# A change to a kernel

A Trainium2 kernel in raw Bass. Each change is traced through the code before it is run; then its result is given, and at the end why.

## The inputs

The reference program's inputs, by name, type and shape:

~~~text
L0_attn_x: float32 [4, 512, 256]
L0_attn_Wqkv: float32 [256, 768]
L0_attn_Wproj: float32 [256, 256]
L0_attn_lambda_q1: float32 [8]
L0_attn_lambda_k1: float32 [8]
L0_attn_lambda_q2: float32 [8]
L0_attn_lambda_k2: float32 [8]
L0_ffn_W1: float32 [8, 256, 512]
L0_ffn_b1: float32 [8, 512]
L0_ffn_W2: float32 [8, 512, 512]
L0_ffn_b2: float32 [8, 512]
L0_ffn_W3: float32 [8, 512, 256]
L0_ffn_b3: float32 [8, 256]
L0_ffn_Wg: float32 [256, 8]
L0_ffn_bg: float32 [8]
~~~

## The kernel

This version passes the check below. Parts that the changes do not touch are left out, as marked.

~~~python
import math
from contextlib import ExitStack
import numpy as np
import concourse.bass as bass
from concourse import mybir
ALU = mybir.AluOpType
ACT = mybir.ActivationFunctionType
F32 = mybir.dt.float32
BF16 = mybir.dt.bfloat16
I32 = mybir.dt.int32
X = mybir.AxisListType.X
P = 128
EPS = 1e-5
NEG = -1e30
class Steps:
    def __init__(self, eng, sem):
        self.eng, self.sem, self.n, self.before = eng, sem, 0, 0
    def done(self, ins):
        ins.then_inc(self.sem, 1)
        self.n += 1
    def wait(self):
        self.eng.wait_ge(self.sem, self.before + self.n)
    def then_wait(self, ins):
        self.done(ins)
        self.wait()
def build(nc, x, Wqkv, Wproj, lq1, lk1, lq2, lk2, W1, b1, W2, b2, W3, b3, Wg, bg, out):
    B, T, D = x.shape
    NE, _, H = W1.shape
    N = B * T
    TT = N // P
    KB = T // P
    NH, HD, VD = 16, 8, 16
    KC = D // P
    HC = H // P
    HG = NH // 4
    GROUPS = 6
    STACK = GROUPS * HD
    MAX_AT = P - 3
    NT = (2 * N) // P + NE - 1
    UNITS = B * HG * 2
# ... lines 41 to 53 left out
    with ExitStack() as ctx:
        def sb(name, shape, dt):
            return ctx.enter_context(nc.sbuf_tensor(name, shape, dt))
        def sem(name):
            return ctx.enter_context(nc.semaphore(name))
        bank = [ctx.enter_context(nc.psum_tensor(f"bank{k}", [P, 512], F32)) for k in range(8)]
# ... lines 60 to 67 left out
        q_ring = big[:, q_at:q_at + q_words].bitcast(BF16).rearrange("p (r h n) -> p r h n", r=4, h=4)
# ... lines 69 to 77 left out
        xnT = in_big(2 * KC * T).rearrange("p (r k n) -> p r k n", r=2, k=KC)
        wqk = in_big(KC * 2 * D).rearrange("p (k n) -> p k n", k=KC)
        wvg = in_big(KC * (D + NE)).rearrange("p (k n) -> p k n", k=KC)
        rest = in_big(2 * T).rearrange("p (r n) -> p r n", r=2)
        parts = in_big(2 * 3 * T, BF16).rearrange("p (r c n) -> p r c n", r=2, c=3)
# ... lines 83 to 89 left out
        logits, eq, oh1, oh2, lg2, pos = route
# ... lines 91 to 96 left out
        bgb = in_big(NE)
# ... lines 98 to 110 left out
        lam_in = in_big(4 * HD).rearrange("p (a d) -> p a d", a=4)
        lam_pr = in_big(2 * HD).rearrange("p (a d) -> p a d", a=2)
        lam_d = in_big(2)
# ... lines 114 to 131 left out
        identb = sb("identb", [P, P], BF16)
        causal = sb("causal", [P, P], BF16)
# ... lines 134 to 139 left out
        k_ring = shared[:, 0:half].bitcast(BF16).rearrange("p (r j n) -> p r j n", r=4, j=2)
# ... lines 141 to 152 left out
        mT = sb("mT", [12, 2, T], BF16)
# ... lines 154 to 160 left out
        ssq_b = ssq[:, 1:].rearrange("p (b g) t s h -> p b (g t s h)", b=B)
        rms = sb("rms", [P, B, HG * KB * 4], F32)
# ... lines 163 to 171 left out
        x_in = [sem(f"x_in{b}") for b in range(B)]
        w_in = sem("w_in")
# ... lines 174 to 181 left out
        part0 = sem("part0")
        rest_ready = sem("rest_ready")
        part1 = sem("part1")
        part2 = sem("part2")
        stacked = [sem("stacked0"), sem("stacked1")]
        vg_ps = sem("vg_ps")
        v_copied = sem("v_copied")
        lg_ready = sem("lg_ready")
        rt = sem("rt")
# ... lines 191 to 195 left out
        lam_ready = sem("lam_ready")
# ... lines 197 to 206 left out
        unit_in = [sem(f"unit_in{r}") for r in range(4)]
        max_rows = [sem(f"max_rows{r}") for r in range(4)]
        s_ps = sem("s_ps")
        s_read = sem("s_read")
        mx_step = sem("mx_step")
        mp_ready = sem("mp_ready")
        st_ps = sem("st_ps")
        exp_done = sem("exp_done")
# ... lines 215 to 218 left out
        at_step = sem("at_step")
        ep = sem("ep")
        ssq_ready = sem("ssq_ready")
        rms_ready = sem("rms_ready")
        dn_ready = [sem("dn_ready0"), sem("dn_ready1")]
# ... lines 224 to 245 left out
        ssq_done = sem("ssq_done")
# ... lines 247 to 249 left out
        dT = (outT, dT_b)
        xv = x.rearrange("b (k p) d -> b p k d", p=P)
        outv = out.rearrange("b (k p) d -> b p k d", p=P)
        def groups_of(width):
            gs = []
            for t in range(KB):
                heads = min(4, 512 // width(t))
                gs += [(t, h, heads, width(t)) for h in range(0, 4, heads)]
            return gs
        A_GROUPS = groups_of(lambda t: P * (t + 1))
# ... lines 260 to 268 stand in the diff
        NS = NG + 1
# ... lines 270 to 275 stand in the diff
            return g if g < M_AT else g + 1
        B_LAST = [max(n for n, g in enumerate(B_GROUPS) if g[0] == kb) for kb in range(KB)]
        def unit_loop(eng, body):
            with eng.Fori(0, UNITS // 4 - 1) as i:
                for r in range(4):
                    body(i, r, False)
            for r in range(4):
                body(UNITS // 4 - 1, r, True)
# ... lines 284 to 288 left out
        def scale_pair(eng, b, k):
            d = d_all[:, 1 + b * HG // 2 + k].rearrange("p t s (h e) -> p (t s h) e", e=VD)
            return eng.tensor_tensor(d, d, rinv[:, b, k * 8 * KB:(k + 1) * 8 * KB].unsqueeze(2).to_broadcast(
                [P, 8 * KB, VD]), ALU.mult)
# ... lines 293 to 302 left out
        W_IN = 16 * (3 + 1 + 4 + 3 + 1)
# ... lines 304 to 309 left out
        def _(sp):
            for b in range(B):
                sp.dma_start(x_all[:, b * KB:(b + 1) * KB, :], xv[b]).then_inc(x_in[b], 16)
                if b == 0:
                    wq = Wqkv.rearrange("(k p) n -> p k n", p=P)
                    sp.dma_start(wqk, wq[:, :, 0:2 * D]).then_inc(w_in, 16)
                    sp.dma_start(wvg[:, :, 0:D], wq[:, :, 2 * D:3 * D]).then_inc(w_in, 16)
                    sp.dma_start(wvg[:, :, D:D + NE], Wg.rearrange("(k p) n -> p k n", p=P)
                                 ).then_inc(w_in, 16)
            def load(i, r):
                if not (isinstance(i, int) and 4 * i + r < 3):
                    sp.wait_ge(exp_done, NS * (4 * i + r - 2) + 3)
                def heads(stack, s):
                    return row(stack[r % 2].rearrange("(g s j) d c n -> s g (d c) j n", s=2, j=2)[s],
                               2 * i + r // 2)
                for s in range(2):
                    rows = slice(STACK * s, STACK * (s + 1))
                    sp.dma_start(q_ring[rows, r, 2 * s:2 * s + 2, :], heads(q_stack, s)
                                 ).then_inc(unit_in[r], 16)
                    sp.dma_start(k_ring[rows, r, :, :], heads(k_stack, s)).then_inc(unit_in[r], 16)
            def put_max(i, r):
                sp.wait_ge(exp_done, NS * (4 * i + r) + M_AT + 1 + 3)
                sp.dma_start(q_ring[MAX_AT:P, r, :, :], mT[:, r % 2, :]).then_inc(max_rows[r], 16)
            n = 0
            for b in range(B):
                for f in range(4):
                    stack = (q_stack, k_stack)[f % 2][f // 2][b * NH:(b + 1) * NH]
                    stack = stack.rearrange("h d g n -> (h d) g n")
                    for c, ready in enumerate((part0, part1, part2)):
                        sp.wait_ge(ready, n + 1)
                        to = stack[:, (Q_IN, K_IN)[f % 2][c]]
                        sp.dma_start(to, parts[:, n % 2, c, :].unsqueeze(1).to_broadcast(list(to.shape))
                                     ).then_inc(stacked[n % 2], 16)
                    n += 1
                if b == 1:
                    sp.wait_ge(stacked[0], 16 * 3 * 4)
                    sp.wait_ge(stacked[1], 16 * 3 * 4)
                    sp.wait_ge(minus_in, 16 * 4)
# ... lines 348 to 359 stand in the diff
                if not (tail and r > 0):
                    load(i + (r + 3) // 4, (r + 3) % 4)
                if not (tail and r == 3):
                    put_max(i + (r + 1) // 4, (r + 1) % 4)
            unit_loop(sp, step)
            sp.wait_ge(exp_done, NS * (UNITS + 1) + 3)
            sp.wait_ge(pv_done, KB * UNITS + KB)
# ... lines 367 to 374 left out
            for b in range(B):
                sp.wait_ge(proj_read, KB * (b + 1))
                sp.dma_start(sums[b * T:(b + 1) * T].rearrange("(k p) d -> p k d", p=P),
# ... lines 378 to 380 left out
            sp.dma_start(out.rearrange("b (p t) d -> (b p) (t d)", p=P // B),
# ... lines 382 to 384 left out
        def _(pool):
# ... lines 386 to 413 left out
            pool.memset(q_ring[:, :, :, :], 0.0).then_inc(rings_set, 1)
            pool.memset(k_ring[:, :, :, :], 0.0).then_inc(rings_set, 1)
            pool.memset(vbuf[:, v_words:], 0.0).then_inc(rings_set, 1)
            pool.memset(v_all[:, :, :, :, VD:VW], 1.0).then_inc(rings_set, 1)
# ... lines 418 to 423 left out
            pool.wait_ge(w_in, W_IN)
# ... lines 425 to 427 left out
            for b in range(B):
                for f in range(4):
                    pool.wait_ge(part1, n + 1)
                    pool.tensor_tensor(parts[:, n % 2, 2, :], rest[:, n % 2, :], parts[:, n % 2, 1, :],
                                       ALU.subtract).then_inc(part2, 1)
                    n += 1
                if b == 0:
                    bs.then_wait(pool.tensor_copy(bias_p[nb, 0, :], bias_in[nb, :]))
                if b == 1:
                    bs.then_wait(pool.tensor_tensor(bias_r[nb, :], bias_in[nb, :], bias_p[nb, 0, :],
                                                    ALU.subtract))
                if b == 2:
                    bs.then_wait(pool.tensor_copy(bias_p[nb, 1, :], bias_r[nb, :]))
            pool.tensor_tensor(bias_p[nb, 2, :], bias_r[nb, :], bias_p[nb, 1, :], ALU.subtract
                               ).then_inc(bias_parts, 1)
            pool.wait_ge(v_copied, TT)
# ... lines 444 to 447 left out
            pool.wait_ge(rt, RT_STEPS)
            pr = Steps(pool, pool_step)
            def scatter_slots(i, r):
# ... lines 451 to 453 left out
                pool.sem_inc(pool_on, 1)
# ... lines 455 to 457 left out
            def difference(i, r):
                d = column(d_all, i + r // 2)[:, :, 1 - r // 2, :]
                pool.wait_ge(s_read, NS * (4 * i + r + 2) + O_AT + 1 + 3)
                pool.sem_inc(pool_on, 1)
                pool.tensor_tensor(d, a1[:, :, :].rearrange("p (t h) e -> p t (h e)", h=4),
                                   a2[:, :, :].rearrange("p (t h) e -> p t (h e)", h=4), ALU.add
                                   ).then_inc(diff_done, 1)
                pool.wait_ge(diff_done, 2 * i + r // 2 + 1)
                pool.sem_inc(pool_on, 1)
                pr.then_wait(pool.tensor_tensor(squares[:, :, :], d, d, ALU.mult))
                sq = squares[:, :, :].rearrange("p t (h e) -> p t h e", h=4)
                for n in (8, 4, 2):
                    pr.then_wait(pool.tensor_tensor(sq[:, :, :, 0:n], sq[:, :, :, 0:n], sq[:, :, :, n:2 * n],
                                                    ALU.add))
                pool.sem_inc(pool_on, 1)
                pool.tensor_tensor(column(ssq, i + r // 2)[:, :, 1 - r // 2, :].unsqueeze(3), sq[:, :, :, 0:1],
                                   sq[:, :, :, 1:2], ALU.add).then_inc(ssq_done, 1)
            STEPS_OF_4 = 4 * 2 + 2 * 4
            def step(i, r, tail):
                if r == 0:
                    pr.before, pr.n = STEPS_OF_4 * i, 0
                for kb in range(KB):
                    if kb == r % 2:
                        scatter_slots(i, r)
                    pool.wait_ge(exp_done, NS * (4 * i + r + 1) + b_place(B_LAST[kb]) + 1 + 3)
                    pool.sem_inc(pool_on, 1)
# ... lines 484 to 486 left out
                if r % 2 == 0:
                    difference(i, r)
                else:
                    if not (tail and r == 3):
                        pool.wait_ge(pv_done, KB * (4 * i + r))
                        g = 2 * i + (r + 1) // 2
                        pool.tensor_copy(v_unit[:, (r + 1) // 2 % 2, :, :, 0:VW], column(v_all, g)
                                         ).then_inc(v_ready, 1)
# ... lines 495 to 504 stand in the diff
            ix.done(pool.tensor_copy(token_i[:, :], slot_sb[:, :, 0]))
            def gather(i, q):
                pool.wait_ge(xT_ps, 2 * i + q + 1)
                ix.done(pool.tensor_copy(idx[:, q, :], column(token_i[:, :].unsqueeze(2), 2 * i + q)))
                ix.wait()
                pool.sem_inc(pool_on, 1)
# ... lines 511 to 513 left out
            def add_rows(i, q):
                ix.done(pool.tensor_copy(idx[:, 2, :], column(token_i[:, :].unsqueeze(2), 2 * i + q)))
                ix.wait()
                pool.wait_ge(y_ready, 2 * i + q + 1 + 2)
                pool.sem_inc(pool_on, 1)
                pool.indirect_dma_start(out=sums, out_offset=bass.IndirectOffsetOnAxis(
                    ap=idx[:, 2, :], axis=0), in_=ybuf[:, q, :], in_offset=None,
                    compute_op=ALU.add).then_inc(added, 16)
                pool.wait_ge(added, 16 * (2 * i + q) + 16)
                pool.sem_inc(rows_free, 1)
# ... lines 524 to 527 left out
            pool.wait_ge(sums_in, 16 * (B + 1))
# ... lines 529 to 539 left out
        def _(act):
            act.dma_start(bgb, bg.rearrange("(o n) -> o n", o=1).broadcast_to([P, NE])).then_inc(w_in, 16)
            for a, v in enumerate((lq1, lk1, lq2, lk2)):
                act.dma_start(lam_in[:, a, :], v.rearrange("(o n) -> o n", o=1).broadcast_to([P, HD])
                              ).then_inc(w_in, 16)
            for o, v in ((0, b1), (H, b2), (2 * H, b3)):
                act.dma_start(bias_in[0:NE, o:o + v.shape[1]], v).then_inc(w_in, 16)
            act.dma_start(wproj_sb[:, :, :], Wproj.rearrange("(k p) n -> p k n", p=P)).then_inc(w_in, 16)
            n = 0
            nv = 0
            def deviations(b):
                act.wait_ge(ve_ready, b + 1)
                act.activation(sd[:, b * KB:(b + 1) * KB], ve[:, b * KB:(b + 1) * KB], ACT.Sqrt
                               ).then_inc(sd_ready, 1)
            def copy_xnT(b):
                act.wait_ge(xnT_ps, b + 1)
                if b >= 2:
                    act.wait_ge(vg_ps, KB * (b - 1))
                for k in range(KC):
                    act.activation(xnT[:, b % 2, k, :], bank[k][:, :], ACT.Copy).then_inc(xnT_ready, 1)
# ... lines 560 to 562 left out
            for b in range(B):
                for f in range(4):
                    act.wait_ge(qk_ps, n + 1)
                    if n >= 2:
                        act.wait_ge(stacked[n % 2], 16 * 3 * (n // 2))
                    act.activation(parts[:, n % 2, 0, :], bank[2 + n % 2][:, :], ACT.Copy).then_inc(part0, 1)
                    n += 1
                if b + 1 < B:
                    copy_xnT(b + 1)
                for k in range(KB):
# ... lines 573 to 596 stand in the diff
            act.wait_ge(bias_saved, 16)
            act.wait_ge(slot_zero, 16)
            act.wait_ge(minus_in, 16 * 4)
            for k in range(2):
                act.wait_ge(stacked[k], 16 * 3 * 8)
            assert UNITS // 4 == NE == (NE - late_experts) * KC and HC % 2 == 0
            def load_weights(i, r):
# ... lines 604 to 610 left out
            def step(i, r, tail):
                load_weights(i, r)
                last = tail and r == 3
                for g, (kb, h0, heads, w) in enumerate(B_GROUPS):
                    n = b_place(g)
                    if n == M_AT + 1 and not last:
                        copy_mT(i + (r + 1) // 4, (r + 1) % 4)
                    if g == OUT_AT:
                        copy_outT(i, r)
                    act.wait_ge(st_ps, NS * (4 * i + r + 1) + n + 1)
                    if g == 0 or B_GROUPS[g - 1][0] != kb:
                        act.wait_ge(pv_done, KB * (4 * i + r) + kb + 1)
                    src = B_BANKS[n % 3][:, 0:w * heads].rearrange("p (h n) -> p h n", h=heads)
                    act.activation(pt[kb][:, h0:h0 + heads, :], src, ACT.Exp, scale=SCALE
# ... lines 625 to 640 stand in the diff
            act.sem_inc(h_ready[1], 2)
            def gelu(layer, i, q):
                act.wait_ge(l_ps[layer], 2 * i + q + 1)
                act.activation(hbuf[:, q, :], bank[q][:, :], ACT.Gelu).then_inc(h_ready[layer], 1)
            def rows_out(i, q):
                act.wait_ge(y_ps, 2 * i + q + 1)
                act.wait_ge(rows_free, 2 * i + q + 1)
                act.activation(ybuf[:, q, :], bank[6 + q][:, 0:D], ACT.Copy,
# ... lines 649 to 660 left out
        def _(dve):
            st = Steps(dve, ln)
            n = 0
            nv = 0
            def norm(b):
                dve.wait_ge(x_in[b], 16)
                t0, t1 = b * KB, (b + 1) * KB
                for t in range(t0, t1):
                    st.done(dve.bn_stats(stats[:, t, :], x_all[:, t, :]))
                st.wait()
                for t in range(t0, t1):
                    st.done(dve.bn_aggr(mv[:, t, :], stats[:, t, :]))
                st.wait()
                dve.tensor_scalar(ve[:, t0:t1], mv[:, t0:t1, 1], EPS, None, ALU.add).then_inc(ve_ready, 1)
                dve.wait_ge(sd_ready, b + 1)
                st.then_wait(dve.reciprocal(rstd[:, t0:t1], sd[:, t0:t1]))
                st.then_wait(dve.tensor_tensor(nwt[:, t0:t1], rstd[:, t0:t1], rstd[:, t0:t1], ALU.mult))
                st.then_wait(dve.tensor_tensor(nwt[:, t0:t1], nwt[:, t0:t1], ve[:, t0:t1], ALU.mult))
                st.then_wait(dve.tensor_scalar(nwt[:, t0:t1], nwt[:, t0:t1], -0.5, 1.5, ALU.mult, ALU.add))
                st.then_wait(dve.tensor_tensor(rstd[:, t0:t1], rstd[:, t0:t1], nwt[:, t0:t1], ALU.mult))
# ... lines 681 to 715 stand in the diff
                dve.wait_ge(s_ps, NS * (4 * i + r) + n + 1)
                src = A_BANKS[n % 3][:, 0:w * heads].rearrange("p (h n) -> p h n", h=heads)
                dve.tensor_reduce(mx[:, r % 2, h0:h0 + heads, t], src, X, ALU.max
                                  ).then_inc(s_read, 2 if first and n == O_AT - 1 else 1)
            def max_part(i, r, k):
                m, rr = mx[:, r % 2], mrest[:, r % 2]
                mp = mparts[:, r % 2].rearrange("p t c h -> p h t c")
                if k == 0:
                    dve.wait_ge(s_read, NS * (4 * i + r + 1) + 3)
                    dve.tensor_copy(mp[:, :, :, 0], m).then_inc(mx_step, 1)
                else:
                    dve.wait_ge(mx_step, 3 * (4 * i + r) + k)
                if k == 1:
                    dve.tensor_tensor(rr, m, mp[:, :, :, 0], ALU.subtract).then_inc(mx_step, 1)
                if k == 2:
# ... lines 731 to 738 stand in the diff
                if lg is lg2:
                    do(dve.scalar_tensor_tensor(out=lg2, in0=oh1, scalar=NEG, in1=logits,
                                                op0=ALU.mult, op1=ALU.add))
                do(dve.tensor_reduce(m, lg, X, ALU.max))
                do(dve.tensor_tensor(eq, lg, over_e(m), ALU.is_equal))
                do(dve.tensor_tensor(eq, eq, rev, ALU.mult))
                do(dve.tensor_reduce(w, eq, X, ALU.max))
                do(dve.tensor_tensor(oh, eq, over_e(w), ALU.is_equal))
            dve.tensor_tensor(oh12, oh1, oh2, ALU.add).then_inc(oh_ready, 1)
# ... lines 748 to 759 stand in the diff
                                 thr.unsqueeze(1).to_broadcast([P, NE, TT]), ALU.is_gt))
            do(dve.tensor_reduce(ctile, full, X, ALU.add))
            do(dve.memset(base[:, 0:1], 0.0))
            for e in range(1, NE):
                do(dve.tensor_tensor(base[:, e:e + 1], base[:, e - 1:e], ctile[:, e - 1:e], ALU.add))
            do(dve.tensor_scalar(base128, base, float(P), None, ALU.mult))
            do(dve.tensor_tensor(pos, bank[4][:, 0:TT * NE].rearrange("p (t e) -> p t e", e=NE),
                                 base128.unsqueeze(1).to_broadcast([P, TT, NE]), ALU.add))
            for c, oh in enumerate((oh1, oh2)):
                do(dve.tensor_tensor(eq, pos, oh, ALU.mult))
                do(dve.tensor_reduce(slot_f[:, c * TT:(c + 1) * TT], eq, X, ALU.add))
            do(dve.tensor_copy(slots_i, slot_f))
            do(dve.tensor_scalar(slot_lo, slots_i, P - 1, None, ALU.bitwise_and))
            do(dve.tensor_scalar(slot_hi, slots_i, 7, None, ALU.logical_shift_right))
            do(dve.tensor_scalar(slot_lo, slot_lo, float(NT + 1), None, ALU.mult))
            dve.tensor_tensor(slot_at[:, :], slot_lo, slot_hi, ALU.add).then_inc(slots_ready, 1)
            do(dve.tensor_tensor(past, tile_no.unsqueeze(2).to_broadcast([P, NT + 1, NE - 1]),
                                 base[:, 1:NE].unsqueeze(1).to_broadcast([P, NT + 1, NE - 1]), ALU.is_ge))
            do(dve.tensor_reduce(texp_f, past, X, ALU.add))
            do(dve.tensor_copy(texp[:, :], texp_f))
            dve.wait_ge(ex9_out, 1)
            do(dve.tensor_reduce(esum, ex9[:, :, 0:NE], X, ALU.add))
# ... lines 782 to 790 left out
            def normalize(i, r, alone=False):
                dve.wait_ge(s_ps, NS * (4 * i + r + 2) + (NS if alone else O_AT + 1))
                dve.reciprocal(rsum[:, r % 2, :], rows_of_bank[:, :, VD]).then_inc(at_step, 1)
                rs = rsum[:, r % 2, :].unsqueeze(2).to_broadcast([P, 4 * KB, VD])
                o = rows_of_bank[:, :, 0:VD]
                dve.wait_ge(at_step, 4 * i + r + 1)
                if r % 2 == 0:
                    dve.scalar_tensor_tensor(out=a2[:, :, :], in0=o, scalar=neglam[:, 0:1], in1=rs,
                                             op0=ALU.mult, op1=ALU.mult).then_inc(s_read, NS if alone else 1)
                else:
                    dve.wait_ge(diff_done, 2 * i + r // 2 + 1)
                    dve.tensor_tensor(a1[:, :, :], o, rs, ALU.mult).then_inc(s_read, NS if alone else 1)
            def step(i, r, tail):
# ... lines 804 to 806 left out
                if not (tail and r == 3):
                    dve.wait_ge(st_ps, NS * (4 * i + r) + M_AT + 1)
                for g in range(NG):
                    if g < 2 and not (tail and r == 3):
                        max_part(i1, r1, 2 * g)
                        max_part(i1, r1, 2 * g + 1)
                    if a_place(g) == O_AT + 1:
                        normalize(i, r, alone=not ahead)
# ... lines 815 to 827 stand in the diff
                e.then_wait(dve.tensor_scalar(rms[:, b, :], rms[:, b, :], -0.5 * c, 1.5 * c, ALU.mult, ALU.add))
# ... lines 829 to 834 stand in the diff
                                  ).then_inc(proj_read, 1)
            def copy_xT(i, q):
                dve.wait_ge(xT_ps, 2 * i + q + 1 + 2)
                dve.tensor_copy(xT[:, q, :, :], bank[4 + q][:, 0:KC * P].rearrange(
                    "p (k n) -> p k n", k=KC)).then_inc(xT_ready, 1)
            def copy_hT(layer, i, q):
                dve.wait_ge(hT_ps[layer], 2 * i + q + 1)
                dve.tensor_copy(hT[:, q, :, :], bank[2 + q][:, :].rearrange("p (k n) -> p k n", k=HC)
# ... lines 843 to 851 left out
            dve.sem_inc(hT_ready[1], 2)
# ... lines 853 to 856 left out
        def _(pe):
            pe.wait_ge(w_in, W_IN)
            pe.wait_ge(consts, CONSTS)
            pe.sem_inc(pv_done, KB)
            pe.sem_inc(xT_ps, 2)
            def transposes(b):
                pe.wait_ge(xn_ready, KB * (b + 1))
                if b > 0:
                    pe.wait_ge(xnT_ready, KC * b)
                for k in range(KC):
                    for t in range(KB):
# ... lines 868 to 873 stand in the diff
            for b in range(B):
                pe.wait_ge(xnT_ready, KC * (b + 1))
                for f in range(4):
                    if n >= 2:
                        pe.wait_ge(rest_ready, n - 1)
                    for k in range(KC):
                        mm = pe.matmul(bank[2 + n % 2][:, :], wqk[:, k, f * P:(f + 1) * P], xnT[:, b % 2, k, :],
# ... lines 881 to 908 stand in the diff
                    pe.wait_ge(max_rows[r], 16 * (i + 1))
                n = b_place(g)
                pe.wait_ge(exp_done, NS * (4 * i + r + 1) + n + 1)
                for c in range(heads):
                    mm = pe.matmul(B_BANKS[n % 3][:, c * w:(c + 1) * w],
                                   k_ring[:, r, (h0 + c) % 2, kb * P:(kb + 1) * P],
                                   q_ring[:, r, h0 + c, kb * P:T], start=True, stop=True)
                last = isinstance(i, int) and 4 * i + r == UNITS - 1
                mm.then_inc(st_ps, 2 if last and n == M_AT - 1 else 1)
            def values(i, r, kb):
# ... lines 919 to 922 left out
                for hh in range(4):
                    mm = pe.matmul(V_BANKS[r % 2][32 * hh:32 * hh + 32, kb * P:T], v_unit[:, r // 2, kb, hh, :],
                                   pt[kb][:, hh, :], start=(kb == 0), stop=(kb == KB - 1),
                                   skip_group_check=True)
                mm.then_inc(pv_done, 1)
            def turn_rows(i, r, alone=False):
                pe.wait_ge(outT_ready, 4 * i + r + 1 + 1)
                pe.wait_ge(s_read, NS * (4 * i + r + 2) + (3 if alone else O_AT + 1))
                for t in range(KB):
                    mm = pe.transpose(A_BANKS[O_AT % 3][:, t * P:(t + 1) * P],
                                      outT[:, (r + 1) % 2, t * P:(t + 1) * P], ident[:, :])
                mm.then_inc(s_ps, NS if alone else 1)
            def turn_max(i, r, alone=False):
                pe.wait_ge(mp_ready, 4 * i + r + 1)
                pe.wait_ge(exp_done, 3 if alone else NS * (4 * i + r) + M_AT + 1)
                for t in range(KB):
                    mm = pe.transpose(B_BANKS[M_AT % 3][0:12, t * P // 2:(t + 1) * P // 2].bitcast(BF16),
                                      mparts[:, r % 2, t, :, :].rearrange("p c h -> p (c h)"), identb[:, :])
                mm.then_inc(st_ps, NS if alone else 1)
            def ranks():
                pe.wait_ge(oh_ready, 1)
                mm = pe.matmul(bank[4][:, 0:TT * NE], below[:, :], oh12.rearrange("p t e -> p (t e)"),
                               start=True, stop=False, skip_group_check=True)
                for t in range(TT - 1):
                    mm = pe.matmul(bank[4][:, (t + 1) * NE:TT * NE].rearrange("p (t e) -> p t e", e=NE), onesb[:, :],
                                   oh12[:, t:t + 1, :].to_broadcast([P, TT - 1 - t, NE]),
                                   start=False, stop=(t == TT - 2), skip_group_check=True)
                mm.then_inc(rank_ps, 1)
# ... lines 951 to 962 stand in the diff
                for what in ORDER:
                    if what == "A" and ahead:
                        scores(i + (r + 2) // 4, (r + 2) % 4, next(a))
                    if what == "B":
                        g = next(b)
                        if g < NG:
                            scores_T(i, r, g)
                        elif not (tail and r == 3):
                            scores_T(i + (r + 1) // 4, (r + 1) % 4, g - NG)
                    if what == "V":
                        values(i, r, next(v))
                    if what == "o":
                        turn_rows(i, r, alone=not ahead)
                    if what == "m" and not (tail and r == 3):
                        turn_max(i + (r + 1) // 4, (r + 1) % 4)
            for g in range(B_AHEAD):
                scores_T(0, 0, g)
            unit_loop(pe, step)
            turn_rows(UNITS // 4, 0, alone=True)
            def turn_differences(b):
                for k in range(KC):
                    pe.wait_ge(dn_ready[k], b + 1)
# ... lines 985 to 991 stand in the diff
            turn_differences(0)
            for b in range(B):
                if b + 1 < B:
                    turn_differences(b + 1)
                pe.wait_ge(dT_ready, KC * (b + 1))
                for t in range(KB):
# ... lines 998 to 1000 left out
                    for k in range(KC):
                        mm = pe.matmul(bank[2 + tt % 2][:, 0:D], dT[b % 2][:, k, t * P:(t + 1) * P],
                                       wproj_sb[:, k, :], start=(k == 0), stop=(k == KC - 1))
                    mm.then_inc(proj_ps, 1)
            pe.wait_ge(proj_read, TT)
            pe.wait_ge(w12_in, 16 * 3 * (UNITS // 4))
            pe.wait_ge(w3_in, 16 * (NE + late_experts))
            pe.wait_ge(bias_in_sb, 16)
            BW = 2 * H + D
# ... lines 1010 to 1013 left out
            def turn_x(i, q):
                pe.wait_ge(gathered[q], 16 * (i + 1))
                for k in range(KC):
                    mm = pe.transpose(bank[4 + q][:, k * P:(k + 1) * P], xg[:, q, k * P:(k + 1) * P], ident[:, :])
                mm.then_inc(xT_ps, 1)
            def layer(o, e, rows, chunks, w, width, bias_at):
                pe.matmul(o, onesb[0:3, :], bias_sb[:, bass.ds(e * BW + bias_at, width)], start=True, stop=False)
                for k in range(chunks):
                    mm = pe.matmul(o, rows[:, k, :], w[:, bass.ds((e * chunks + k) * width, width)],
                                   start=False, stop=(k == chunks - 1))
                return mm
            def layer1(i, q):
# ... lines 1026 to 1028 left out
                layer(bank[q][:, :], e, xT[:, q], KC, w1_sb, H, 0).then_inc(l_ps[0], 1)
            def layer2(i, q, e):
                pe.wait_ge(hT_ready[0], 2 * i + q + 1)
                layer(bank[q][:, :], e, hT[:, q], HC, w2_sb, H, H).then_inc(l_ps[1], 1)
            def layer3(i, q, e):
                pe.wait_ge(hT_ready[1], 2 * i + q + 1 + 2)
                pe.wait_ge(y_ready, 2 * i + q + 1)
                layer(bank[6 + q][:, 0:D], e, hT[:, q], HC, w3_sb, D, 2 * H).then_inc(y_ps, 1)
            def turn_h(layer, i, q):
# ... lines 1038 to 1040 left out
                for k in range(HC):
                    mm = pe.transpose(bank[2 + q][:, k * P:(k + 1) * P], hbuf[:, q, k * P:(k + 1) * P], ident[:, :])
                mm.then_inc(hT_ps[layer], 1)
# ... lines 1044 to 1083 left out
~~~

## The check

Each version is built for the chip and then run in the instruction-level simulator with its race detector on. The run must end, and the outputs must be finite and agree with the reference within bounds. A version can fail by a data race, a semaphore race, a deadlock, NaN or inf, wrong values, a read of memory that it has not written, or a refusal by the build. The simulator fills memory that was never written with NaN and refuses most reads of bytes that still belong to an earlier tile.

## Change 1, to the kernel above

~~~diff
--- before.py
+++ after.py
@@ -260,9 +260,9 @@
         B_GROUPS = groups_of(lambda t: T - P * t)
         NG = len(A_GROUPS)
         assert len(B_GROUPS) == NG
-        ORDER = "AABBAoBmABABAABVBBAVBAVABABV"
+        ORDER = "AABBAoBABBmAAABBVBAVBAVABABV"
         OUT_AT = 2
-        B_AHEAD = 2
+        B_AHEAD = 3
         assert ORDER.count("A") == ORDER.count("B") == NG
         A_BANKS, B_BANKS = (bank[0], bank[1], bank[7]), (bank[2], bank[3], bank[5])
         V_BANKS = (bank[4], bank[6])
@@ -270,6 +270,7 @@
         O_AT = ORDER[:ORDER.index("o")].count("A")
         M_AT = ORDER[:ORDER.index("m")].count("B") + B_AHEAD
         assert NS % 3 == 0 and 2 < O_AT < NG and 2 < M_AT < NG
+        EARLY = [range(f * NG // 4, (f + 1) * NG // 4) for f in range(4)]
         def a_place(g):
             return g if g < O_AT else g + 1
         def b_place(g):
@@ -348,12 +349,12 @@
                     sp.wait_ge(rings_set, 2)
                     for u in range(3):
                         load(0, u)
+            put_max(0, 0)
             sp.wait_ge(xn_ready, TT)
             sp.dma_start(xn_rows[N:], xn_all[:, 0, :]).then_inc(xn_saved, 16)
             sp.dma_start(xn_rows[0:N].rearrange("(t p) d -> p t d", p=P), xn_all).then_inc(xn_saved, 16)
             sp.wait_ge(stacked[0], 16 * 3 * 8)
             sp.wait_ge(stacked[1], 16 * 3 * 8)
-            put_max(0, 0)
             sp.wait_ge(bias_parts, 1)
             sp.dma_start(bias_rows.rearrange("c e n -> e c n"), bias_p[0:NE]).then_inc(bias_saved, 16)
             def step(i, r, tail):
@@ -495,10 +496,11 @@
                 pool.wait_ge(scattered[r], 16 * (i + 1))
                 assert r < 3 or pr.n == STEPS_OF_4
             unit_loop(pool, step)
-            difference(UNITS // 4, 0)
             for b in range(B):
                 pool.wait_ge(norms_ready, b + 1)
                 scale_pair(pool, b, 1).then_inc(dn_ready[1], 1)
+                if b == 0:
+                    difference(UNITS // 4, 0)
             pool.dma_start(slot_sb[:, :, :], slot_rows.rearrange("(p j) c -> p j c", p=P)).then_inc(slots_in, 16)
             pool.wait_ge(slots_in, 16)
             ix = Steps(pool, idx_ready)
@@ -573,24 +575,26 @@
                     act.wait_ge(vg_ps, nv + 1)
                     act.wait_ge(rings_set, 4)
                     act.activation(v_all[:, b * HG:(b + 1) * HG, k, :, 0:VD],
-                                   bank[4 + nv % 4][:, 0:D].rearrange("p (g h e) -> p g h e", g=HG, h=4),
+                                   bank[4 + nv % 3][:, 0:D].rearrange("p (g h e) -> p g h e", g=HG, h=4),
                                    ACT.Copy).then_inc(v_copied, 1)
                     nv += 1
                 if b + 2 < B:
                     deviations(b + 2)
+            act.sem_inc(exp_done, 3)
+            act.wait_ge(st_ps, NS)
+            act.activation(mT[:, 0, :], B_BANKS[M_AT % 3][0:12, 0:T // 2].bitcast(BF16), ACT.Copy
+                           ).then_inc(exp_done, NS)
             act.wait_ge(lam_ready, 1)
             act.activation(lam_e, lam_d, ACT.Exp).then_inc(lam_exp, 1)
             act.wait_ge(ex9_in, 1)
             act.activation(ex9, ex9, ACT.Exp).then_inc(ex9_out, 1)
-            act.sem_inc(exp_done, 3)
-            def copy_mT(i, r, alone=False):
-                act.wait_ge(st_ps, NS * (4 * i + r) + (NS if alone else M_AT + 1))
+            def copy_mT(i, r):
+                act.wait_ge(st_ps, NS * (4 * i + r) + M_AT + 1)
                 act.activation(mT[:, r % 2, :], B_BANKS[M_AT % 3][0:12, 0:T // 2].bitcast(BF16), ACT.Copy
-                               ).then_inc(exp_done, NS if alone else 1)
+                               ).then_inc(exp_done, 1)
             def copy_outT(i, r):
                 act.wait_ge(pv_done, KB * (4 * i + r) + KB)
                 act.activation(outT[:, (r + 1) % 2, :], V_BANKS[(r + 1) % 2][:, :], ACT.Copy).then_inc(outT_ready, 1)
-            copy_mT(0, 0, alone=True)
             act.wait_ge(rt, RT_STEPS)
             act.wait_ge(slots_ready, 1)
             act.wait_ge(xn_saved, 16 * 2)
@@ -625,16 +629,19 @@
                                    ).then_inc(exp_done, 2 if last and n == M_AT - 1 else 1)
             act.sem_inc(outT_ready, 1)
             unit_loop(act, step)
+            act.wait_ge(ssq_ready, 1)
+            act.activation(rms[:, 0:B - 1, :], ssq_b[:, 0:B - 1], ACT.Sqrt).then_inc(rms_ready, 1)
             copy_outT(UNITS // 4, 0)
-            act.wait_ge(ssq_ready, 1)
-            act.activation(rms[:, :, :], ssq_b, ACT.Sqrt).then_inc(rms_ready, 1)
             for b in range(B):
                 act.wait_ge(dT_ps, b + 1)
                 if b >= 2:
                     act.wait_ge(proj_ps, KB * (b - 1))
                 for k in range(KC):
-                    act.activation(dT[b % 2][:, k, :], bank[4 * (b % 2) + k][:, :], ACT.Copy
+                    act.activation(dT[b % 2][:, k, :], bank[4 * ((b + 1) % 2) + k][:, :], ACT.Copy
                                    ).then_inc(dT_ready, 1)
+                if b == 0:
+                    act.wait_ge(ssq_ready, 2)
+                    act.activation(rms[:, B - 1, :], ssq_b[:, B - 1], ACT.Sqrt).then_inc(rms_ready, 1)
             act.wait_ge(slots_in, 16)
             act.sem_inc(rows_free, 2)
             act.sem_inc(y_ready, 2)
@@ -681,35 +688,6 @@
                 for t in range(t0, t1):
                     dve.tensor_scalar(xn_all[:, t, :], x_all[:, t, :], mv[:, t, 0:1], rstd[:, t:t + 1],
                                       ALU.subtract, ALU.mult).then_inc(xn_ready, 1)
-            norm(0)
-            norm(1)
-            dve.wait_ge(w_in, W_IN)
-            st.then_wait(dve.tensor_tensor(lam_pr, lam_in[:, 0:4:2, :], lam_in[:, 1:4:2, :], ALU.mult))
-            dve.tensor_reduce(lam_d, lam_pr, X, ALU.add).then_inc(lam_ready, 1)
-            for b in range(B):
-                for f in range(4):
-                    dve.wait_ge(part0, n + 1)
-                    if n >= 2:
-                        dve.wait_ge(part2, n - 1)
-                    dve.tensor_tensor(rest[:, n % 2, :], bank[2 + n % 2][:, :], parts[:, n % 2, 0, :],
-                                      ALU.subtract).then_inc(rest_ready, 1)
-                    if n >= 2:
-                        dve.wait_ge(stacked[n % 2], 16 * 3 * (n // 2))
-                    dve.wait_ge(rest_ready, n + 1)
-                    dve.tensor_copy(parts[:, n % 2, 1, :], rest[:, n % 2, :]).then_inc(part1, 1)
-                    n += 1
-                for k in range(KB):
-                    dve.wait_ge(vg_ps, nv + 1)
-                    dve.wait_ge(v_copied, nv + 1)
-                    dve.tensor_tensor(logits[:, nv, :], bank[4 + nv % 4][:, D:D + NE], bgb, ALU.add
-                                      ).then_inc(lg_ready, 1)
-                    nv += 1
-                if b + 2 < B:
-                    norm(b + 2)
-            s = Steps(dve, rt)
-            do = s.then_wait
-            def over_e(v):
-                return v.unsqueeze(2).to_broadcast([P, TT, NE])
             def maxima(i, r, g, first=False):
                 t, h0, heads, w = A_GROUPS[g]
                 n = a_place(g)
@@ -731,8 +709,46 @@
                     dve.tensor_copy(mp[:, :, :, 1], rr).then_inc(mx_step, 1)
                 if k == 3:
                     dve.tensor_tensor(mp[:, :, :, 2], rr, mp[:, :, :, 1], ALU.subtract).then_inc(mp_ready, 1)
+            dve.sem_inc(s_read, 3)
+            norm(0)
+            norm(1)
+            dve.wait_ge(w_in, W_IN)
+            st.then_wait(dve.tensor_tensor(lam_pr, lam_in[:, 0:4:2, :], lam_in[:, 1:4:2, :], ALU.mult))
+            dve.tensor_reduce(lam_d, lam_pr, X, ALU.add).then_inc(lam_ready, 1)
+            for b in range(B):
+                for f in range(4):
+                    dve.wait_ge(part0, n + 1)
+                    if n >= 2:
+                        dve.wait_ge(part2, n - 1)
+                    dve.tensor_tensor(rest[:, n % 2, :], bank[2 + n % 2][:, :], parts[:, n % 2, 0, :],
+                                      ALU.subtract).then_inc(rest_ready, 1)
+                    if n >= 2:
+                        dve.wait_ge(stacked[n % 2], 16 * 3 * (n // 2))
+                    dve.wait_ge(rest_ready, n + 1)
+                    dve.tensor_copy(parts[:, n % 2, 1, :], rest[:, n % 2, :]).then_inc(part1, 1)
+                    n += 1
+                    if b == B - 1:
+                        for g in EARLY[f]:
+                            maxima(0, 0, g, first=True)
+                if b == B - 1:
+                    for k in range(4):
+                        max_part(0, 0, k)
+                for k in range(KB):
+                    dve.wait_ge(vg_ps, nv + 1)
+                    dve.wait_ge(v_copied, nv + 1)
+                    dve.tensor_tensor(logits[:, nv, :], bank[4 + nv % 3][:, D:D + NE], bgb, ALU.add
+                                      ).then_inc(lg_ready, 1)
+                    nv += 1
+                    if b == B - 1:
+                        for g in EARLY[k]:
+                            maxima(0, 1, g, first=True)
+                if b + 2 < B:
+                    norm(b + 2)
+            s = Steps(dve, rt)
+            do = s.then_wait
+            def over_e(v):
+                return v.unsqueeze(2).to_broadcast([P, TT, NE])
             dve.wait_ge(lg_ready, TT)
-            dve.sem_inc(s_read, 3)
             dve.wait_ge(consts, CONSTS)
             rev = rev8.unsqueeze(1).to_broadcast([P, TT, NE])
             for lg, m, w, oh in ((logits, m1, wm, oh1), (lg2, m2, wm2, oh2)):
@@ -748,12 +764,6 @@
             do(dve.tensor_tensor(ex9[:, :, 0:NE], logits, over_e(m1), ALU.subtract))
             dve.tensor_tensor(ex9[:, :, NE:9], m2.unsqueeze(2), m1.unsqueeze(2), ALU.subtract
                               ).then_inc(ex9_in, 1)
-            for g in range(NG):
-                maxima(0, 0, g, first=True)
-            for k in range(4):
-                max_part(0, 0, k)
-            for g in range(NG):
-                maxima(0, 1, g, first=True)
             dve.wait_ge(rank_ps, 2)
             do(dve.tensor_copy(cnt, bank[6][:, 0:NE]))
             do(dve.tensor_tensor(full, cnt.unsqueeze(2).to_broadcast([P, NE, TT]),
@@ -815,13 +825,14 @@
                     if ahead:
                         maxima(i2, r2, g)
             unit_loop(dve, step)
-            normalize(UNITS // 4, 0, alone=True)
             e = Steps(dve, ep)
-            dve.wait_ge(ssq_done, 2 * (UNITS // 4) + 1)
-            dve.tensor_scalar(ssq_b, ssq_b, 1.0 / VD, EPS, ALU.mult, ALU.add).then_inc(ssq_ready, 1)
-            dve.wait_ge(rms_ready, 1)
             c = 1.0 - LAMBDA_INIT
-            for b in range(B):
+            def mean_squares(b0, b1):
+                dve.wait_ge(ssq_done, HG * b1 + 1)
+                dve.tensor_scalar(ssq_b[:, b0:b1], ssq_b[:, b0:b1], 1.0 / VD, EPS, ALU.mult, ALU.add
+                                  ).then_inc(ssq_ready, 1)
+            def norms(b):
+                dve.wait_ge(rms_ready, 1 if b < B - 1 else 2)
                 e.then_wait(dve.reciprocal(rinv[:, b, :], rms[:, b, :]))
                 e.then_wait(dve.tensor_tensor(rms[:, b, :], rinv[:, b, :], rinv[:, b, :], ALU.mult))
                 e.then_wait(dve.tensor_tensor(rms[:, b, :], rms[:, b, :], ssq_b[:, b, :], ALU.mult))
@@ -829,6 +840,13 @@
                 dve.tensor_tensor(rinv[:, b, :], rinv[:, b, :], rms[:, b, :], ALU.mult).then_inc(norms_ready, 1)
                 dve.wait_ge(norms_ready, b + 1)
                 scale_pair(dve, b, 0).then_inc(dn_ready[0], 1)
+            mean_squares(0, B - 1)
+            norms(0)
+            normalize(UNITS // 4, 0, alone=True)
+            for b in range(1, B - 1):
+                norms(b)
+            mean_squares(B - 1, B)
+            norms(B - 1)
             for tt in range(TT):
                 dve.wait_ge(proj_ps, tt + 1)
                 dve.tensor_tensor(x_all[:, tt, :], x_all[:, tt, :], bank[2 + tt % 2][:, 0:D], ALU.add
@@ -868,6 +886,18 @@
                         mm = pe.transpose(bank[k][:, t * P:(t + 1) * P],
                                           xn_all[:, b * KB + t, k * P:(k + 1) * P], ident[:, :])
                 mm.then_inc(xnT_ps, 1)
+            def scores(i, r, g, first=False):
+                t, h0, heads, w = A_GROUPS[g]
+                if g == 0:
+                    pe.wait_ge(unit_in[r], 16 * 4 * (i + 1))
+                n = a_place(g)
+                pe.wait_ge(s_read, NS * (4 * i + r) + n + 1)
+                for c in range(heads):
+                    o = A_BANKS[n % 3][:, c * w:(c + 1) * w]
+                    pe.matmul(o, q_ring[0:MAX_AT, r, h0 + c, t * P:(t + 1) * P],
+                              k_ring[0:MAX_AT, r, (h0 + c) % 2, 0:w], start=True, stop=False)
+                    mm = pe.matmul(o[:, t * P:(t + 1) * P], identb[:, :], causal[:, :], start=False, stop=True)
+                mm.then_inc(s_ps, 2 if first and n == O_AT - 1 else 1)
             n = 0
             nv = 0
             transposes(0)
@@ -881,28 +911,22 @@
                                        start=(k == 0), stop=(k == KC - 1))
                     mm.then_inc(qk_ps, 1)
                     n += 1
+                    if b == B - 1:
+                        for g in EARLY[f]:
+                            scores(0, 0, g, first=True)
                 if b + 1 < B:
                     transposes(b + 1)
                 for t in range(KB):
-                    if nv >= 4:
-                        pe.wait_ge(lg_ready, nv - 3)
+                    if nv >= 3:
+                        pe.wait_ge(lg_ready, nv - 2)
                     for k in range(KC):
-                        mm = pe.matmul(bank[4 + nv % 4][:, 0:D + NE], xnT[:, b % 2, k, t * P:(t + 1) * P],
+                        mm = pe.matmul(bank[4 + nv % 3][:, 0:D + NE], xnT[:, b % 2, k, t * P:(t + 1) * P],
                                        wvg[:, k, :], start=(k == 0), stop=(k == KC - 1))
                     mm.then_inc(vg_ps, 1)
                     nv += 1
-            def scores(i, r, g, first=False):
-                t, h0, heads, w = A_GROUPS[g]
-                if g == 0:
-                    pe.wait_ge(unit_in[r], 16 * 4 * (i + 1))
-                n = a_place(g)
-                pe.wait_ge(s_read, NS * (4 * i + r) + n + 1)
-                for c in range(heads):
-                    o = A_BANKS[n % 3][:, c * w:(c + 1) * w]
-                    pe.matmul(o, q_ring[0:MAX_AT, r, h0 + c, t * P:(t + 1) * P],
-                              k_ring[0:MAX_AT, r, (h0 + c) % 2, 0:w], start=True, stop=False)
-                    mm = pe.matmul(o[:, t * P:(t + 1) * P], identb[:, :], causal[:, :], start=False, stop=True)
-                mm.then_inc(s_ps, 2 if first and n == O_AT - 1 else 1)
+                    if b == B - 1:
+                        for g in EARLY[t]:
+                            scores(0, 1, g, first=True)
             def scores_T(i, r, g):
                 kb, h0, heads, w = B_GROUPS[g]
                 if g == 0:
@@ -951,12 +975,9 @@
                 for t in range(TT):
                     mm = pe.matmul(bank[6][:, 0:NE], onesb[:, :], oh12[:, t, :], start=(t == 0), stop=(t == TT - 1))
                 mm.then_inc(rank_ps, 1)
-            for g in range(NG):
-                scores(0, 0, g, first=True)
+            pe.wait_ge(lg_ready, TT)
+            turn_max(0, 0, alone=True)
             ranks()
-            turn_max(0, 0, alone=True)
-            for g in range(NG):
-                scores(0, 1, g, first=True)
             def step(i, r, tail):
                 ahead = not (tail and r >= 2)
                 a, b, v = iter(range(NG)), iter(range(B_AHEAD, NG + B_AHEAD)), iter(range(KB))
@@ -985,7 +1006,7 @@
                     if b >= 2:
                         pe.wait_ge(dT_ready, KC * (b - 1))
                     for t in range(KB):
-                        mm = pe.transpose(bank[4 * (b % 2) + k][:, t * P:(t + 1) * P],
+                        mm = pe.transpose(bank[4 * ((b + 1) % 2) + k][:, t * P:(t + 1) * P],
                                           d_all[:, 1 + b * HG // 2 + k, t].rearrange("p s n -> p (s n)"),
                                           ident[:, :])
                 mm.then_inc(dT_ps, 1)
~~~

### Trace

1. The diff, hunk by hunk.
- Constants: `ORDER` gets a new string, `B_AHEAD` goes 2 to 3, `EARLY` is added.
- sp: `put_max(0, 0)` moves ahead of the `xn_ready` wait (`exp_done`, `max_rows[0]`, `mT`).
- pool: the last `difference` moves after the first `scale_pair`.
- act, v copy: `bank[4 + nv % 4]` becomes `bank[4 + nv % 3]`. The first `mT` copy and `sem_inc(exp_done, 3)` move earlier.
- act, end: the `rms` Sqrt is split in two; `dT` reads `bank[4 * ((b + 1) % 2) + k]`.
- dve: `sem_inc(s_read, 3)` moves ahead of `norm(0)`, and the first two units' `maxima` and the first unit's `max_part` move into the last batch; logits use three banks; `norms` and `mean_squares` are split by batch.
- pe: `scores` is defined earlier and called inside the last batch; vg uses three banks; `turn_max(0, 0)` precedes `ranks`; the difference transposes swap banks.

2. `ORDER` comes first, since `M_AT`, `O_AT` and pe's walk rest on it. The old string splits as `AABBA` o `B` m `ABABAAB` V `BBA` V `BA` V `ABAB` V. A: 3+0+4+1+1+2 = 11. B: 2+1+3+2+1+2 = 11. The passing code asserts both equal `NG`, so `NG` is 11. `groups_of` agrees for KB = 4: widths 128, 256, 384, 512 give 4, 2, 1, 1 heads per group, hence 1+2+4+4 = 11 groups, and `NS` = 12.

3. The new string splits as `AABBA` o `BABB` m `AAABB` V `BBA` V `BA` V `ABAB` V. Lengths: 5+1+4+1+5+1+3+1+2+1+4+1 = 29, against 28 before. A: 3+1+3+1+1+2 = 11. B: 2+3+2+2+1+2 = 12.

4. Is the twelfth B a miscount? From the first V on, both strings read `VBBAVBAVABABV`, with five B and four A. The heads are therefore compared alone. Old head `AABBAoBmABABAAB` holds 7 A and 6 B. New head `AABBAoBABBmAAABB` holds 7 A, and its B letters are two, then one, two, two: 7. The totals are 11 A and 12 B, and the extra letter also explains the length of 29.

5. What does the code do with 12? The unchanged line `assert ORDER.count("A") == ORDER.count("B") == NG` follows the banner constants directly. It evaluates 11 == 12, which is false whatever `NG` is. It sits in `build`, outside any engine block and under no condition, so constructing the kernel raises there, before any instruction of the changed blocks is emitted. Could `B_AHEAD = 3` be meant to absorb the extra B? The assert does not mention `B_AHEAD`. pe's iterator `iter(range(B_AHEAD, NG + B_AHEAD))` also yields just 11 values, so a twelfth `next(b)` would run out. The two places agree that 12 is not allowed.

6. The remaining places, taken as if the assert were met. `O_AT` = 3 as before. `M_AT` = 5 + 3 = 8, and 8 % 3 = 2 keeps `bank[5]`. `EARLY` is 0–1, 2–4, 5–7, 8–10, which covers all 11 groups once.

7. Early scores use banks 0, 1, 7. Does vg still touch bank 7? `nv % 3` gives banks 4, 5, 6 on pe, act and dve alike. Reuse: at nv = 3 pe waits `lg_ready` 1, and dve raises that after `v_copied` for the same nv, so both readers of bank 4 are finished. Banks 0 and 1 were last read by act's `xnT` copies, and pe waits `xnT_ready` at `KC * (b + 1)` before the last batch's matmuls. These close.

8. Counts of the early unit: `s_read` starts at 3. Scores at place n wait for n + 1, so place 3's bank must have been read for place 0. Place 3 is the skipped `O_AT`, covered by the increment of 2 at n = 2. After unit 0, `s_read` = 3 + 12 = 15, which is what `max_part` k = 0 waits for (`NS + 3`). dve's interleave matches pe's: each f projects, then scores; dve subtracts, then takes maxima. No cycle appears.

9. First maximum: pe's `turn_max(0, 0, alone=True)` waits `mp_ready` 1 and `exp_done` 3. act's `sem_inc(exp_done, 3)` now precedes its `st_ps` wait, and the copy adds 12, giving 15. sp's `put_max(0, 0)` waits for 8 + 1 + 3 = 12. sp blocks there after the last batch's stack DMAs, and the work act does up to the copy needs nothing that sp issues later. Bank 5 is free because pe first waits `lg_ready` TT. This closes.

10. Tail: `mean_squares(0, B - 1)` waits `ssq_done` at HG(B − 1) + 1. Each trip of the loop performs two differences and the last one comes after it, so HG·B arrive before the final difference, and the first wait is met. pool needs only `norms_ready` 1 before that difference. dve runs `norms(0)` before `normalize`, and act runs the first Sqrt before `copy_outT`, so no ring of waits forms. `norms(B - 1)` waits `rms_ready` 2; act's second Sqrt follows the batch 0 `dT` copies, which need `dn_ready` 1 from `norms(0)` and from pool. The swapped banks use the same expression in writer and reader. Nothing fails among the printed lines here.

11. Weighing: no race or ring of waits was found in the moved blocks. One fault is certain and precedes everything at run time: the schedule string holds 12 B against 11 A, and the assert right below it compares them. The forecast is that the build stops at that assert, so the kernel is refused before simulation.

Verdict before the run: the build refuses it (chance of passing: 3 in 100).

### Result

The version passed the check.

## Why change 1 passed

A near version failed with a data race:

~~~text
PsumBankConflict: PSUM bank conflict (core 0): PE WRITE(bank0) and the earlier DVE READ(bank0) both use PSUM bank 0, partitions 0-31, and nothing orders them: the earlier instruction is DVE instruction #720 and engine PE is only synchronized with DVE instructions through #719.
Prior Instruction I-2492 : DVE Reciprocal wait:S[s_ps]>=420 out=[dt.float32@rsum_set:[[32, 128], [1, 16]]] in=[dt.float32@bank0_set+16:[[512, 128], [32, 16]]]  update:S[at_step]++1
[cut]
~~~

From that version to this one:

~~~diff
--- before.py
+++ after.py
@@ -638,5 +638,5 @@
                     act.wait_ge(proj_ps, KB * (b - 1))
                 for k in range(KC):
-                    act.activation(dT[b % 2][:, k, :], bank[4 * (b % 2) + k][:, :], ACT.Copy
+                    act.activation(dT[b % 2][:, k, :], bank[4 * ((b + 1) % 2) + k][:, :], ACT.Copy
                                    ).then_inc(dT_ready, 1)
                 if b == 0:
@@ -1007,5 +1007,5 @@
                         pe.wait_ge(dT_ready, KC * (b - 1))
                     for t in range(KB):
-                        mm = pe.transpose(bank[4 * (b % 2) + k][:, t * P:(t + 1) * P],
+                        mm = pe.transpose(bank[4 * ((b + 1) % 2) + k][:, t * P:(t + 1) * P],
                                           d_all[:, 1 + b * HG // 2 + k, t].rearrange("p s n -> p (s n)"),
                                           ident[:, :])
~~~

The riskiest place is the tail, where `norms(0)` now runs before `normalize(UNITS // 4, 0, alone=True)`. `norms(0)` raises `dn_ready[0]` to 1, so pe can begin `turn_differences(0)` while dve still has to read the last rows in bank 0: `O_AT` is 3 and `A_BANKS[O_AT % 3]` is `bank[0]`.

The near version wrote batch 0 to `bank[4 * (b % 2) + k]`, banks 0 and 1. Its message names a PE write against the DVE Reciprocal #720, waiting `s_ps` >= 420, which is 12 × 34 + 12, the `alone` wait. PE is synchronized only through #719, likely the `scale_pair` of `norms(0)`.

With `bank[4 * ((b + 1) % 2) + k]` batch 0 takes banks 4 and 5. Their act readers finished before pe's last `turn_rows`, which waits `outT_ready` 34. Batch 1 takes bank 0 only after `pe.wait_ge(dn_ready[k], b + 1)` reaches 2; dve raises that in `norms(1)`, after `normalize`, and VectorE's queue is strict FIFO.

The old expression was safe in the kernel before the change because `normalize` preceded every `scale_pair`.

The rule is the Trainium skill's PSUM page: two engines on one bank and quadrant must be ordered. The message agrees.

On a chip. No chip run of this version is shown, and a pass in the simulator leaves that open.

The trace in hindsight. Steps 3 to 5 went wrong. They counted 12 B in the new `ORDER` and called the build refusal certain. The passing build met `assert ORDER.count("A") == ORDER.count("B") == NG`, and the near run's 420 fits `NS` = 12, so `NG` = 11. The result thus leaves four B after the first V, where steps 3 and 4 counted five. The agreement with a length of 29 came from the same reading, so it was no independent check.

Step 10 looked at the real risk and passed over it: "The swapped banks use the same expression in writer and reader." It assumed matching was enough and never asked which bank the delayed `normalize` still reads. `A_BANKS[O_AT % 3]` with `O_AT` = 3, and `dn_ready[0]` raised by `norms(0)` ahead of `normalize`, would have shown why batch 0 had to leave bank 0. The counts in steps 6 to 9 agree with the printed code.

To carry over. When a tail is reordered so that a semaphore is raised before an older PSUM read on the same engine, find which bank the released TensorE write takes first and which later wait orders it after that read.
